# A change to a kernel

A Trainium2 kernel in raw Bass. Each change is traced through the code before it is run; then its result is given, and at the end why.

## The inputs

From the reference program:

~~~python
kernel_name = 'mk_early_fusion_embed_d1_tok_img768_r4_a48635'
~~~

The reference program's inputs, by name, type and shape:

~~~text
x: float32 [64, 3, 64, 64]
x_txt: int32 [64, 32]
fside_BS_position: float32 [64, 32]
fside_BS_age: float32 [64, 32]
itok_BS_0_3: int32 [64, 32]
L0_tok_gamma: float32 [768]
L0_tok_beta: float32 [768]
L0_tok_W_proj: float32 [192, 768]
L0_tok_b_proj: float32 [192]
L0_txt_token_emb: float32 [8000, 192]
L0_txt_seg_emb: float32 [4, 192]
L0_txt_w_age: float32 [1, 191]
L0_txt_b_age: float32 [1, 191]
L0_txt_w0_age: float32 [1, 1]
L0_txt_b0_age: float32 [1, 1]
L0_txt_w_abs: float32 [1, 191]
L0_txt_b_abs: float32 [1, 191]
L0_txt_w0_abs: float32 [1, 1]
L0_txt_b0_abs: float32 [1, 1]
L0_txt_alpha_age: float32 []
L0_txt_alpha_abs: float32 []
L0_txt_alpha_seg: float32 []
L0_attn_bm_in_w: float32 [384, 192]
L0_attn_bm_in_b: float32 [384]
L0_attn_bm_out_w: float32 [192, 192]
L0_attn_bm_out_b: float32 [192]
L0_attn_m_in_w: float32 [768, 192]
L0_attn_m_conv_w: float32 [384, 4]
L0_attn_m_conv_b: float32 [384]
L0_attn_m_xproj_w: float32 [44, 384]
L0_attn_m_dt_w: float32 [384, 12]
L0_attn_m_dt_b: float32 [384]
L0_attn_m_A_log: float32 [384, 16]
L0_attn_m_D: float32 [384]
L0_attn_m_out_w: float32 [192, 384]
L0_attn_ln_g: float32 [192]
L0_attn_ln_b: float32 [192]
L0_ffn_router_w: float32 [8, 192]
L0_ffn_Wg: float32 [8, 768, 192]
L0_ffn_Wu: float32 [8, 768, 192]
L0_ffn_Wd: float32 [8, 192, 768]
~~~

## The kernel

This version passes the check below. Parts that the changes do not touch are left out, as marked.

~~~python
from contextlib import ExitStack
import math
import concourse.bass as bass
from concourse import mybir
F32 = mybir.dt.float32
BF16 = mybir.dt.bfloat16
I32 = mybir.dt.int32
F16 = mybir.dt.float16
ALU = mybir.AluOpType
ACT = mybir.ActivationFunctionType
AX = mybir.AxisListType
B, L, LI, LT = 64, 48, 16, 32
D, DI, NS, R = 192, 384, 16, 12
KH = D // 2
PD = 768
CB = 8
NCH = B // CB
T = CB * L
NT = T // 128
NC = DI // 128
NG = 4
# ... lines 22 to 24 left out
NRING = 4
HALF = GN // 2
AHEAD = 2
KC = 3
EPS = 1e-5
E, HF = 8, 768
NTOK = B * L
NTT = NTOK // 128
NJ = 2 * NTT + E - 1
# ... lines 34 to 50 left out
def build_mamba(nc, a, dram, ident, logits, sem):
    with ExitStack() as ctx:
# ... lines 53 to 61 left out
        w2t = sb("w2t", [128, NC, D])
# ... lines 63 to 101 left out
        xT = sb("xT", [KH + 1, 2, CB, L])
# ... lines 103 to 109 left out
        ring = sb("ring", [128, NRING, GN, T])
# ... lines 111 to 116 left out
        x1 = sb("x1", [128, NT, D])
# ... lines 118 to 126 left out
        outw = ring[0:KH, 2, :, :].rearrange("p n t -> p (n t)")[:, 0:2 * DI].rearrange("p (j o) -> p j o", j=2)
        bmoT = ring[0:KH, 3, :, :].rearrange("p n t -> p (n t)")[:, 0:2 * D].rearrange("p (j o) -> p j o", j=2)
# ... lines 129 to 133 left out
        py = pb("py", [128, 512])
# ... lines 135 to 144 left out
        set_act = sem("setup_act")
# ... lines 146 to 150 left out
        crep_in = [sem(f"c_spread{i}") for i in range(NG)]
        da_ok = sem("decay_ready")
        dtu_ok = sem("step_times_input")
        dbu_ok = sem("dbu_ready")
# ... lines 155 to 173 left out
        fv = Steps(sem("front_dve"), "pstat paggr pneg res1 res2 res3 clamp img txt1 txt2 txt3 hstat haggr x1")
        fp = Steps(sem("front_pool"), "scaled theta turn round")
        fa = Steps(sem("front_act"), "lnp rsp sin lin lnh rsh")
# ... lines 177 to 231 left out
        def pool_keep(gp, c):
            gp.wait_ge(fv.sem, fv.after("x1", c))
# ... lines 234 to 240 left out
        def act_keep(act, c):
            act.wait_ge(fv.sem, fv.after("x1", c))
            wait(act, qfree, QJ * (c - 1) + 2)
            act.activation(x1[:], x1_new[:], ACT.Copy).then_inc(x1_ok, 1)
        def pe_img(pe, c):
            pe.wait_ge(patch_in, 32 * c + 32)
            wait(pe, qfree, QJ * (c - 2) + 2)
            for k in range(PD // 128):
                mm = pe.matmul(pq[:, 0:D], pT[:, k, :], gw[:, k, :], start=(k == 0), stop=(k == PD // 128 - 1))
            mm.then_inc(img_ps, 1)
# ... lines 251 to 301 left out
        def act_sin(act, c):
            act.wait_ge(fv.sem, fv.after("paggr", c))
            wait(act, fv.sem, fv.after("img", c - 1))
# ... lines 305 to 313 left out
            act.activation(resid[:, :, :, D - 1:D], theta[:, :, :, D - 1:D], ACT.Copy).then_inc(fa.sem, 1)
        def dve_embed(v, c):
            v.wait_ge(img_ps, c + 1)
            wait(v, fv.sem, fv.after("img", c - 1))
            v.wait_ge(fv.sem, fv.after("pneg", c))
            v.scalar_tensor_tensor(img_t[:], proj_sum[:], pneg[:], pq[:, 0:D], ALU.mult, ALU.add).then_inc(img_sb, 1)
            v.wait_ge(img_sb, c + 1)
            v.wait_ge(fa.sem, fa.after("rsp", c))
            wait(v, fv.sem, fv.after("x1", c - 1))
            wait(v, hb_next_ok, c)
            v.scalar_tensor_tensor(h_new[:, 0, :], img_t[:], prs[:, 1:2], proj_bias[:], ALU.mult, ALU.add).then_inc(fv.sem, 1)
            v.wait_ge(fa.sem, fa.after("lin", c))
            v.wait_ge(rows_in, 64 * c + 64)
            for t in range(2):
                o = v.scalar_tensor_tensor(h_new[:, 1 + t, :], resid[:, 0, t, :], am[:, 0:1], tok_rows[:, t, :], ALU.mult, ALU.add)
            o.then_inc(fv.sem, 1)
            v.wait_ge(fv.sem, fv.after("txt1", c))
            for t in range(2):
                o = v.scalar_tensor_tensor(h_new[:, 1 + t, :], resid[:, 1, t, :], am[:, 1:2], h_new[:, 1 + t, :], ALU.mult, ALU.add)
            o.then_inc(fv.sem, 1)
            v.wait_ge(fv.sem, fv.after("txt2", c))
            for t in range(2):
                o = v.scalar_tensor_tensor(h_new[:, 1 + t, :], seg_rows[:, t, :], alpha[:, 2:3], h_new[:, 1 + t, :], ALU.mult, ALU.add)
            o.then_inc(fv.sem, 1)
            v.wait_ge(fv.sem, fv.after("txt3", c))
            for t in range(NT):
                o = v.bn_stats(hst[:, t, :], h_new[:, t, :])
            o.then_inc(fv.sem, 1)
            v.wait_ge(fv.sem, fv.after("hstat", c))
            wait(v, fa.sem, fa.after("lnh", c - 1))
            wait(v, fv.sem, fv.after("x1", c - 1))
            alone(v)
            for t in range(NT):
                o = v.bn_aggr(hmv[:, t, :], hst[:, t, :])
            o.then_inc(fv.sem, 1)
        def act_embed_rs(act, c):
            act.wait_ge(fv.sem, fv.after("haggr", c))
            act.activation(hrs[:, 0, :], hmv[:, :, 1], ACT.Ln, bias=eps[:]).then_inc(fa.sem, 1)
            act.wait_ge(fa.sem, fa.after("lnh", c))
            act.activation(hrs[:, 1, :], hrs[:, 0, :], ACT.Exp, scale=-0.5).then_inc(fa.sem, 1)
        def dve_x1(v, c):
            v.wait_ge(fa.sem, fa.after("rsh", c))
            v.wait_ge(fv.sem, fv.after("haggr", c))
            wait(v, x1_ok, c)
            if not isinstance(c, int) or c > 0:
                wait(v, full[JOB["xT1"][0]], nfull[JOB["xT1"][0]] * (c - 1) + JOB["xT1"][1] + 1)
            for t in range(NT):
                o = v.tensor_scalar(x1_new[:, t, :], h_new[:, t, :], hmv[:, t, 0:1], hrs[:, 1, t:t + 1], ALU.subtract, ALU.mult)
            o.then_inc(fv.sem, 1)
        def pe_xT(pe, c):
            pe.wait_ge(fv.sem, fv.after("x1", c))
            for k in range(2):
                p = job_start(pe, f"xT{k}", c)
                for t in range(NT):
                    mm = pe.transpose(p[0:KH, 128 * t:128 * t + 128], x1_new[:, t, k * KH:(k + 1) * KH], ident[:])
                mm.then_inc(jsem(f"xT{k}", "full"), 1)
        def act_xT(act, c):
            if not isinstance(c, int) or c > 0:
                wait(act, full[JOB[f"xz1_{2 * NC - 1}"][0]], nfull[JOB[f"xz1_{2 * NC - 1}"][0]] * (c - 1) + JOB[f"xz1_{2 * NC - 1}"][1] + 1)
                wait(act, full[JOB[f"xz1_{2 * NC - 2}"][0]], nfull[JOB[f"xz1_{2 * NC - 2}"][0]] * (c - 1) + JOB[f"xz1_{2 * NC - 2}"][1] + 1)
            for k in range(2):
                p = job_wait(act, f"xT{k}", c)
                act.activation(xT[0:KH, k, :, 0:LI], p[0:KH, 0:128].rearrange("p (b l) -> p b l", b=CB), ACT.Copy)
                o = act.activation(xT[0:KH, k, :, LI:L], p[0:KH, 128:T].rearrange("p (b l) -> p b l", b=CB), ACT.Copy)
                o.then_inc(jsem(f"xT{k}", "free"), 1)
# ... lines 379 to 384 stand in the diff
                    rows = KH + k
                    mm = pe.matmul(p[:, 0:T], wxz[0:rows, d, k, 128 * o:128 * o + 128], xT[0:rows, k].rearrange("p b l -> p (b l)"), start=(k == 0), stop=(k == 1))
                mm.then_inc(jsem(f"xz{d}_{o}", "full"), 1)
        def act_xz(act, c, d, tiles):
            e = 2 * c + d
            if tiles[0] >= NC:
                wait(act, gated, NC * (e - 2) + tiles[-1] - NC + 1)
            else:
                wait(act, dv.sem, dv.after("r", e - 1))
            for o in tiles:
                p = job_wait(act, f"xz{d}_{o}", c)
                if o < NC:
                    out = xc[:, o, :, KC:KC + L]
                    op = act.activation(out, p[:, 0:T].rearrange("p (b l) -> p b l", b=CB), ACT.Copy)
                else:
                    op = act.activation(zs[:, d, o - NC, :], p[:, 0:T], ACT.Copy)
                op.then_inc(jsem(f"xz{d}_{o}", "free"), 1)
        def pe_conv(pe, c, d, tiles):
            for o in tiles:
                job_read(pe, f"xz{d}_{o}", c)
                p = job_start(pe, f"cv{d}_{o}", c)
                for k in range(KC + 1):
                    at = k if d == 0 else 2 * KC - k
                    mm = pe.matmul(p[:, 0:T], tap_diag[:, o, k, :], xc[:, o, :, at:at + L], start=(k == 0), stop=(k == KC))
                mm.then_inc(jsem(f"cv{d}_{o}", "full"), 1)
        def act_conv(act, c, d):
            e = 2 * c + d
            p = job_wait(act, f"cv{d}_0", c)
            wait(act, dv.sem, dv.after("dt", e - 1))
            act.activation(ea[:, 0, :], p[:, 0:T], ACT.Identity, bias=cb[:, 0:1]).then_inc(jsem(f"cv{d}_0", "free"), 1)
        def act_silu(act, c, d):
            e = 2 * c + d
            act.preload_act_table_set("silu_and_others")
            if not isinstance(c, int) or c < NCH:
                job_read(act, f"cv{d}_0", c)
                wait(act, y_ok, UD * (e - 1))
                act.activation(u[:, d, 0], ea[:, 0], ACT.Silu).then_inc(ds.sem, 1)
                for o in range(1, NC):
                    p = job_wait(act, f"cv{d}_{o}", c)
                    act.activation(u[:, d, o], p[:, 0:T], ACT.Silu, bias=cb[:, o:o + 1]).then_inc(jsem(f"cv{d}_{o}", "free"), 1)
            if not isinstance(e, int) or e > 0:
                before = (c, 0) if d == 1 else (c - 1, 1)
                job_read(act, f"xz{before[1]}_{2 * NC - 1}", before[0])
                job_read(act, f"xz{before[1]}_{2 * NC - 2}", before[0])
                act.activation(zs[:, 1 - d], zs[:, 1 - d], ACT.Silu).then_inc(zs_ok, 1)
            act.preload_act_table_set("natural_log_exp_and_others")
        def pe_bc(pe, c, d):
            e = 2 * c + d
            pe.wait_ge(ds.sem, ds.after("silu", e))
            for o in range(1, NC):
                job_read(pe, f"cv{d}_{o}", c)
            p = job_start(pe, f"bc{d}", c)
            for i in range(NC):
                mm = pe.matmul(p[0:2 * NS + R, 0:T], xpw[:, i, :], u[:, d, i, :], start=(i == 0), stop=(i == NC - 1))
            mm.then_inc(jsem(f"bc{d}", "full"), 1)
        def act_bc(act, c, d):
            e = 2 * c + d
            p = job_wait(act, f"bc{d}", c)
            wait(act, bc_out, 16 * e)
            act.activation(proj[:], p[0:2 * NS + R, 0:T], ACT.Copy).then_inc(jsem(f"bc{d}", "free"), 1)
        def sp_bc(sp, c, d):
# ... lines 446 to 448 left out
            for ng in range(NG):
                wait(sp, brep_in[ng], 16 * (e - 1))
                alone(sp)
                wait(sp, crep_in[ng], 16 * (e - 1))
# ... lines 453 to 485 left out
        def dve_steps(v, c, d):
            e = 2 * c + d
            v.wait_ge(ds.sem, ds.after("ln", e))
            v.scalar_tensor_tensor(dt_[:, d], dtu[:, d], 0.0, dt_[:, d], ALU.max, ALU.add).then_inc(dv.sem, 1)
            v.wait_ge(ds.sem, ds.after("w", e))
            err = ea[:].rearrange("p o (b l) -> p (o b) l", l=L)
            v.scalar_tensor_tensor(err, one_plus, -1.0, err, ALU.add, ALU.subtract).then_inc(dv.sem, 1)
            v.wait_ge(dv.sem, dv.after("r", e))
            v.tensor_tensor(dt_[:, d], dt_[:, d], ea[:], ALU.subtract).then_inc(dv.sem, 1)
        def sp_spread(sp, c, d, ng, which):
            e = 2 * c + d
            wait(sp, bc_out, 16 * (e + 1))
            alone(sp)
            last_use = UD * (e - 1) + UD - NG + ng + 1
            if which == "B":
                wait(sp, dbu_ok, last_use)
            else:
                wait(sp, hc_ok, 2 * last_use)
            alone(sp)
            dst, landed, at = (brep, brep_in, 0) if which == "B" else (crep, crep_in, NS)
            src = dram["bc"][d, at + GN * ng:at + GN * ng + GN, :].rearrange("n t -> (n t)").partition_broadcast(128)
            sp.dma_start(dst[:, ng].rearrange("p n t -> p (n t)"), src).then_inc(landed[ng], 16)
        def unit(w):
            d, r = divmod(w, UD)
            o, ng = divmod(r, NG)
            return d, o, ng
        def half_of(t, i):
            return t[:, HALF * i:HALF * i + HALF].rearrange("p n t -> p (n t)")
        def act_decay(act, c, w):
            d, o, ng = unit(w)
            act.wait_ge(dv.sem, dv.after("dt", 2 * c + d))
            lo = 1 if d == 0 else 0
            src = dt_[:, d, o, :].rearrange("p (b l) -> p b l", b=CB)[:, :, lo:lo + L - 1]
            for i in range(2):
                H = 2 * (U2 * c + w) + i
                wait(act, hc_ok, H - 1)
                x0 = states[i][:, 0:HALF * T].rearrange("p (n b l) -> p n b l", n=HALF, b=CB)
                start = states[i][:, 0:HALF * T].rearrange("p (m l) -> p m l", l=L)[:, :, (L - 1) * d:(L - 1) * d + 1]
                act.activation(start, zero_cols[:].unsqueeze(2), ACT.Copy)
                for k in range(HALF):
                    n = ng * GN + HALF * i + k
                    op = act.activation(x0[:, k, :, lo:lo + L - 1], src, ACT.Exp, scale=aneg[:, o, n:n + 1])
                op.then_inc(da_ok, 1)
        def pool_input(gp, c, w):
            d, o, ng = unit(w)
            e, U = 2 * c + d, U2 * c + w
            gp.wait_ge(dv.sem, dv.after("dt", e))
            if ng == 0:
                gp.tensor_tensor(dtu[:, d, o, :], dt_[:, d, o, :], u[:, d, o, :], ALU.mult).then_inc(dtu_ok, 1)
                gp.wait_ge(dtu_ok, NC * e + o + 1)
            if isinstance(c, int) and c == 0 and w == 1:
                gp.wait_ge(dbu_ok, 1)
            gp.wait_ge(brep_in[ng], 16 * (e + 1))
            wait(gp, y_ok, U + 1 - NRING)
            wait(gp, scan_ok, 2 * (U - AHEAD) + 1)
            gp.tensor_tensor(ring[:, w % NRING], dtu[:, d, o, :].unsqueeze(1).to_broadcast([128, GN, T]), brep[:, ng], ALU.mult).then_inc(dbu_ok, 1)
        def dve_input(v):
            v.wait_ge(dv.sem, dv.after("dt", 0))
# ... lines 544 to 560 stand in the diff
            d, o, ng = unit(w)
            e, U = 2 * c + d, U2 * c + w
            if ng == 0:
                wait(pe, y_sb, NC * e + o)
            for i in range(GN):
                if i % HALF == 0:
                    pe.wait_ge(hc_ok, 2 * U + i // HALF + 1)
                mm = pe.matmul(py[:, 0:T], ident[:], ring[:, w % NRING, i, :], start=(ng == 0 and i == 0), stop=False)
            if ng == NG - 1:
                mm = pe.matmul(py[:, 0:T], skip_diag[:, o, :], u[:, d, o, :], start=False, stop=True)
            mm.then_inc(y_ok, 1)
        def act_y(act, c, d, o):
            wait(act, qfull, QJ * (c - 1) + 2)
            act.wait_ge(filled, 32)
            act.wait_ge(y_ok, U2 * c + UD * d + NG * (o + 1))
            for lo, hi in ((0, LI), (LI, L)):
                yv = py[:, 0:T].rearrange("p (b l) -> p b l", b=CB)[:, :, lo:hi]
                op = act.activation(yg[:, d, o, CB * lo:CB * hi].rearrange("p (b l) -> p b l", b=CB), yv, ACT.Copy)
            op.then_inc(y_sb, 1)
        def pool_gate(gp, c, d, o):
            e = 2 * c + d
            gp.wait_ge(zs_ok, e + 1)
            gp.wait_ge(y_sb, NC * e + o + 1)
            for lo, hi in ((0, LI), (LI, L)):
                zv = zs[:, d, o, :].rearrange("p (b l) -> p b l", b=CB)[:, :, lo:hi]
                yv = yg[:, d, o, CB * lo:CB * hi].rearrange("p (b l) -> p b l", b=CB)
                op = gp.tensor_tensor(yv, yv, zv, ALU.mult)
            op.then_inc(gated, 1)
        def pe_out(pe, c, tiles):
            pe.wait_ge(gated, NC * (2 * c + 2))
            wait(pe, qfree, QJ * c + tiles[0] // 2)
            for t in tiles:
                at = D * (t % 2)
                for i in range(2 * NC):
                    pe.matmul(pq[:, at:at + D], yg[:, i // NC, i % NC, 128 * t:128 * t + 128], w2t[:, i % NC, :], start=(i == 0), stop=False)
                mm = pe.matmul(pq[:, at:at + D], ones[0:1, :], outb[:], start=False, stop=True)
            mm.then_inc(qfull, 1)
        def dve_out(v, c, tiles):
            if tiles[0] == 0:
                v.wait_ge(x1_ok, c + 1)
                wait(v, h2_out, 16 * c)
            v.wait_ge(qfull, QJ * c + tiles[0] // 2 + 1)
            n = len(tiles)
            v.tensor_tensor(h2[:, tiles[0]:tiles[0] + n, :], pq[:, 0:n * D].rearrange("p (t k) -> p t k", k=D), x1[:, tiles[0]:tiles[0] + n, :], ALU.add).then_inc(qfree, 1)
        def dve_stat(v, c):
            v.wait_ge(qfree, QJ * c + 2)
            for t in range(NT):
                o = v.bn_stats(qst[:, t, :], h2[:, t, :])
            o.then_inc(qv.sem, 1)
            v.wait_ge(qv.sem, qv.after("stat", c))
            alone(v)
            for t in range(NT):
                o = v.bn_aggr(qmv[:, t, :], qst[:, t, :])
            o.then_inc(qv.sem, 1)
        def act_rs(act, c):
            act.wait_ge(qv.sem, qv.after("aggr", c))
            act.activation(qrs[:, 0, :], qmv[:, :, 1], ACT.Ln, bias=eps[:]).then_inc(qa.sem, 1)
            act.wait_ge(qa.sem, qa.after("ln", c))
            act.activation(qrs[:, 1, :], qrs[:, 0, :], ACT.Exp, scale=-0.5).then_inc(qa.sem, 1)
# ... lines 620 to 648 left out
            wait(eng, x3_out, 32 * c)
            wait(eng, qfull, QJ * (c - 1) + 4)
            alone(eng)
            for t in range(NT):
                o = eng.tensor_scalar(x3[:, t, :], h2[:, t, :], qmv[:, t, 0:1], qrs[:, 1, t:t + 1], ALU.subtract, ALU.mult)
            o.then_inc(qp.sem, 1)
        def sp_store(sp, c, what):
            if what == "h2":
                sp.wait_ge(qp.sem, qp.after("h2", c))
            else:
                sp.wait_ge(qp.sem, qp.after("x3", c))
            alone(sp)
            rows, src, done = (dram["out"], h2, h2_out) if what == "h2" else (dram["x3"][:, 0:D], x3, x3_out)
            sp.dma_start(rows_of(rows, c), src[:]).then_inc(done, 16)
            if what == "x3":
                sp.dma_start(rows_of(dram["x3"][:, D:XR], c), x3[:, :, 128:D]).then_inc(x3_out, 16)
        def rows_of(table, c):
            return table[0:NTOK, :].rearrange("(p c t) d -> c p t d", c=NCH, t=NT)[bass.ds(c, 1)].rearrange("a p t d -> p (a t) d")
        def pe_x3T(pe, c, k):
            pe.wait_ge(qp.sem, qp.after("x3", c))
            wait(pe, qfree, QJ * c + 2 + k)
            if k == 0:
                pe.wait_ge(img_sb, min(c + 3, NCH) if isinstance(c, int) else c + 3)
            for t in range(NT):
                mm = pe.transpose(pq[0:KH, 128 * t:128 * t + 128], x3[:, t, k * KH:(k + 1) * KH], ident[:])
            mm.then_inc(qfull, 1)
        def act_x3T(act, c, k):
            act.wait_ge(qfull, QJ * c + 3 + k)
            if k == 0:
                act.wait_ge(fv.sem, fv.after("clamp", min(c + 2, NCH - 1) if isinstance(c, int) else c + 2))
            act.activation(x3T[:, k, :], pq[0:KH, 0:T], ACT.Copy).then_inc(qfree, 1)
        def pe_router(pe, c):
            wait(pe, qfree, QJ * c + 4)
            for t in range(NT):
                for k in range(2):
                    mm = pe.matmul(pq[:, E * t:E * t + E], x3T[:, k, 128 * t:128 * t + 128], rw[:, k, :], start=(k == 0), stop=(k == 1))
            mm.then_inc(qfull, 1)
        def dve_router(v, c):
            v.wait_ge(qfull, QJ * c + QJ)
            v.tensor_copy(logits[:, bass.ds(NT * c, NT), :].rearrange("p t e -> p (t e)"), pq[:, 0:NT * E]).then_inc(qfree, 1)
        block = ctx.enter_context(nc.Block())
        fold_loads = [(bm_in.rearrange("p d j k -> p (d j k)"), a["bm_in"]), (inT.rearrange("p j o -> p (j o)"), a["inT"])]
        tau_loads = [
            (w_tau[:].rearrange("p s k -> p (s k)"), a["w_tau"].partition_broadcast(128)),
            (b_tau[:].rearrange("p s k -> p (s k)"), a["b_tau"].partition_broadcast(128)),
            (alpha[:], a["alpha"].partition_broadcast(128)),
        ]
        proj_loads = [(tgam, a["tgam"]), (projT.rearrange("p k o -> p (k o)"), a["projT"]), (tbet, a["tbet"]), (projb, a["projb"])]
        loads = [
            (cw[:].rearrange("p o k -> p (o k)"), a["cw"]), (cb[:], a["cb"]), (dskip[:], a["dskip"]),
            (aneg[:].rearrange("p o n -> p (o n)"), a["a_log"]),
            (outw.rearrange("p j o -> p (j o)"), a["outw"]), (bmoT.rearrange("p j o -> p (j o)"), a["bmoT"]),
            (xpw[:, :, 0:2 * NS], a["xpw_bc"].rearrange("p (i k) -> p i k", i=NC) if len(a["xpw_bc"].shape) == 2 else a["xpw_bc"]),
            (xpw[:, :, 2 * NS:2 * NS + R], a["xpw_dt"].rearrange("p (i k) -> p i k", i=NC) if len(a["xpw_dt"].shape) == 2 else a["xpw_dt"]),
            (dtw[2 * NS:2 * NS + R, :], a["dtw"]), (dtb[:], a["dtb"]),
            (outb[:], a["outb"]), (ln_g[:], a["ln_g"].partition_broadcast(128)), (ln_b[:], a["ln_b"].partition_broadcast(128)),
            (rw[:].rearrange("p k e -> p (k e)"), a["rw"]),
        ]
# ... lines 707 to 712 stand in the diff
            sp.dma_start(ids[:], a["ids"][0:1].rearrange("a p k -> p (a k)")).then_inc(ids_in, 16)
            sp.dma_start(taus[:], a["taus"][0:1].rearrange("a p k -> p (a k)")).then_inc(ids_in, 16)
            sp.dma_start(ptok[:], a["p_tok"][0:1].rearrange("a p k -> p (a k)")).then_inc(patch_in, 16)
            for dst, src in fold_loads:
                sp.dma_start(dst, src).then_inc(fold_in, 16)
            for dst, src in loads:
                sp.dma_start(dst, src).then_inc(w_in, 16)
        def act_loads(act):
            for dst, src in proj_loads:
                act.dma_start(dst, src).then_inc(proj_in, 16)
            act.dma_start(pT[:].rearrange("p k t -> p (k t)"), a["p_T"][0:1].rearrange("a p k -> p (a k)")).then_inc(patch_in, 16)
        def pool_setup(gp):
            gp.memset(ones[:], 1.0)
            gp.memset(ident[:], 0.0).then_inc(set_pool, 1)
            gp.memset(spare, 0.0).then_inc(set_pool, 1)
            gp.wait_ge(set_pool, 2)
            gp.affine_select(out=ident[:], in_=ident[:], compare_op=ALU.not_equal, fill=1.0, base=0, pattern=[[-1, 128]], channel_multiplier=1).then_inc(set_pool, 1)
        def dve_setup(v):
            v.memset(xc[:].rearrange("p o b l -> p (o b l)"), 0.0)
            v.memset(zero_cols[:], 0.0)
            v.memset(xT[KH:KH + 1].rearrange("p k b l -> p (k b l)"), 1.0)
            v.memset(eps[:], EPS)
            v.memset(halfpi[:], math.pi / 2)
            v.memset(mask[:], 1.0).then_inc(set_dve, 1)
            v.wait_ge(set_dve, 1)
            for q in range(4):
                o = v.memset(mask[LT * q:LT * q + 5, :], 0.0)
            o.then_inc(set_dve, 1)
            v.wait_ge(set_dve, 2)
            v.wait_ge(proj_in, 16 * len(proj_loads))
            for k in range(PD // 128):
                v.tensor_scalar(gw[:, k, :], projT[:, k, :], tgam[:, k:k + 1], None, ALU.mult)
            v.wait_ge(set_pool, 3)
            for k in range(PD // 128):
                o = v.tensor_scalar(betas[:, k, :], ones[:], tbet[:, k:k + 1], None, ALU.mult)
            o.then_inc(set_dve, 1)
            v.wait_ge(tau_in, 16 * len(tau_loads))
            v.tensor_scalar(am[:], alpha[:, 0:2], mask[:], None, ALU.mult)
        def dve_diagonals(v):
            v.wait_ge(w_in, LOADED)
            v.wait_ge(set_pool, 3)
            for o in range(NC):
                v.tensor_scalar(skip_diag[:, o, :], ident[:], dskip[:, o:o + 1], None, ALU.mult)
                for k in range(KC + 1):
                    v.tensor_scalar(tap_diag[:, o, k, :], ident[:], cw[:, o, k:k + 1], None, ALU.mult)
        def dve_negate(v):
            v.wait_ge(set_act, 2)
            v.tensor_scalar(aneg[:], aneg[:], -1.0, None, ALU.mult).then_inc(set_dve, 1)
            v.wait_ge(set_dve, 4)
        def pe_fold_in(pe, some):
            for i in some:
                d, k, h = GROUPS[i]
                if i >= len(banks):
                    pe.wait_ge(set_act, group_out(i - len(banks)))
                for j in range(2):
                    mm = pe.matmul(banks[i % len(banks)][0:KH + k, 0:DI], bm_in[:, d, j, KH * k:KH * (k + 1) + k], inT[:, j, DI * h:DI * h + DI], start=(j == 0), stop=(j == 1))
                mm.then_inc(set_pe, 1)
        def group_out(i):
            return i + 3
        def act_fold_in(act, some):
            for i in some:
                d, k, h = GROUPS[i]
                act.wait_ge(set_pe, i + 2)
                act.activation(wxz[0:KH + k, d, k, DI * h:DI * h + DI], banks[i % len(banks)][0:KH + k, 0:DI], ACT.Copy).then_inc(set_act, 1)
        def pe_setup(pe):
            pe.wait_ge(proj_in, 16 * len(proj_loads))
            pe.wait_ge(set_dve, 3)
            pe.wait_ge(set_pool, 3)
            for k in range(PD // 128):
                pe.matmul(pf[1][:, 0:D], ones[:], gw[:, k, :], start=(k == 0), stop=(k == PD // 128 - 1))
            for k in range(PD // 128):
                pe.matmul(pf[0][:, 0:D], betas[:, k, :], projT[:, k, :], start=(k == 0), stop=False)
# ... lines 785 to 791 stand in the diff
            act.preload_act_table_set("natural_log_exp_and_others")
            act.wait_ge(set_pe, 1)
            act.activation(proj_sum[:], pf[1][:, 0:D], ACT.Copy)
            act.activation(proj_bias[:], pf[0][:, 0:D], ACT.Copy).then_inc(set_act, 1)
# ... lines 796 to 827 stand in the diff
        def plan(c, first, last, fetch):
            slots = [[] for _ in range(U2)]
            def put(stage, at, chunk, k):
                for w, names in stage.items():
                    if 0 <= at + w < U2:
                        slots[at + w] += [(s, chunk, k) for s in names]
            spread = [[] for _ in range(U2)]
            for d in range(2):
                for which, at in SPREAD.items():
                    for ng in range(NG):
                        w = UD * d + at + ng
                        if w >= 0:
                            spread[w].append(("spread", c, (d, ng, which)))
                        elif not last:
                            spread[w + U2].append(("spread", c + 1, (d, ng, which)))
            taken = [[] for _ in range(U2)]
            for step in ("y_out", "gate"):
                for d in range(2):
                    for o in range(NC):
                        w = UD * d + NG * o + (TAKEN if step == "y_out" else GATES[d][o])
                        if w < U2:
                            taken[w].append((step, c, (d, o)))
                        elif not first:
                            taken[w - U2].append((step, c - 1, (d, o)))
            put(DIR, 0, c, 1)
            if not first:
                put(BACK, 0, c - 1, 0)
            put(KEEP, 0, c, 0)
            if first:
                put({0: FETCH[10] + FETCH[14] + FETCH[19] + FETCH[23]}, 0, 1, 0)
            if fetch:
                put(FETCH, 0, c + 2, 0)
            if last:
                slots[UD + 2].append(("silu", c + 1, 0))
            else:
                put(FRONT, 0, c + 1, 0)
                put(DIR, UD, c + 1, 0)
                put(DIR, U2, c + 1, 1)
            for w in range(U2):
                if w + AHEAD < U2:
                    yield "ahead", c, w + AHEAD
                elif not last:
                    yield "ahead", c + 1, w + AHEAD - U2
                yield "scan", c, w
                if w + 1 < U2:
                    yield "decay", c, w + 1
                elif not last:
                    yield "decay", c + 1, 0
                yield from spread[w]
                if w:
                    yield "sum", c, w - 1
                elif not first:
                    yield "sum", c - 1, U2 - 1
                yield from taken[w]
                yield from slots[w]
        def in_order(stage, c, k):
            return [(s, c, k) for w in sorted(stage) for s in stage[w]]
        def early():
            yield "pstat", 0, 0
            yield "phase", 0, 0
            yield "rows", 0, 0
            yield "turns", 0, 0
            yield "reduce", 0, 0
            yield "diagonals", 0, 0
            yield "sin", 0, 0
            yield "rest", 0, 0
            for step in ("embed", "embed_rs", "x1", "negate", "xT", "xT_out"):
                yield step, 0, 0
        def prologue():
            gates = ("z01", "z01_out", "z2", "z2_out")
            direction = list(in_order(DIR, 0, 0))
            yield from [step for step in direction if step[0] not in gates]
            yield "fold_out", 0, 0
            for which, at in SPREAD.items():
                for ng in range(NG):
                    if at + ng < 0:
                        yield "spread", 0, (0, ng, which)
            yield "input", 0, 0
            for w in range(1, AHEAD):
                yield "ahead", 0, w
            yield "decay", 0, 0
            yield from [step for step in direction if step[0] in gates]
            yield from in_order({w: DIR[w] for w in DIR if w < 0}, 0, 1)
        def epilogue():
            c = NCH - 1
            yield "sum", c, U2 - 1
            yield "y_out", c, (1, NC - 1)
            yield "gate", c, (1, NC - 1)
            yield from in_order(BACK, c, 0)
        def at_start(c):
            return isinstance(c, int) and c == 0
        def at_end(c):
            return isinstance(c, int) and c == NCH - 1
        def run(eng, steps, plan_steps):
            for what, c, k in plan_steps:
                if what in steps:
                    steps[what](eng, c, k)
        def program(eng, steps):
            run(eng, steps, early())
            set_up(eng)
# ... lines 928 to 934 stand in the diff
            run(eng, steps, epilogue())
        @block.sync
        def _(sp):
            sp_setup(sp)
            sp.wait_ge(set_pool, 3)
            sp.dma_start(dram["x3"][NTOK:NTOK + 128, :], spare).then_inc(filled, 16)
            sp.dma_start(dram["out"][NTOK:NTOK + 128, :], spare[:, 0:D]).then_inc(filled, 16)
            program(sp, {
                "load": lambda e, c, k: sp_load(e, c),
                "h2": lambda e, c, k: sp_store(e, c, "h2"),
                "x3": lambda e, c, k: sp_store(e, c, "x3"),
                "bc_store": lambda e, c, d: sp_bc(e, c, d),
                "spread": lambda e, c, k: sp_spread(e, c, *k),
            })
            sp.wait_ge(h2_out, 16 * NCH)
            sp.wait_ge(x3_out, 32 * NCH)
            sp.wait_ge(filled, 32)
        @block.gpsimd
        def _(gp):
            pool_setup(gp)
            gp.wait_ge(tau_in, 16 * len(tau_loads))
            program(gp, {
                "rows": lambda e, c, k: pool_rows(e, c),
                "phase": lambda e, c, k: pool_phase(e, c),
                "turns": lambda e, c, k: None if at_start(c) else whole_turns(e, c),
                "keep": lambda e, c, k: pool_keep(e, c),
                "kept": lambda e, c, k: pool_kept(e, c),
                "ahead": pool_input,
                "gate": lambda e, c, k: pool_gate(e, c, *k),
                "h2_norm": lambda e, c, k: None if at_end(c) else scale_h2(e, c),
                "h2": lambda e, c, k: None if at_end(c) else gain_h2(e, c),
                "x3": lambda e, c, k: None if at_end(c) else norm_x3(e, c),
            })
        @block.scalar
        def _(act):
            act_setup(act)
            program(act, {
                "rest": lambda e, c, k: act_rest(e),
                "fold_out": lambda e, c, k: act_w2t(e),
                "sin": lambda e, c, k: act_sin(e, c),
                "embed_rs": lambda e, c, k: act_embed_rs(e, c),
                "xT_out": lambda e, c, k: act_xT(e, c),
                "keep_x1": lambda e, c, k: act_keep(e, c),
                "x01_out": lambda e, c, d: act_xz(e, c, d, (0, 1)),
                "x2_out": lambda e, c, d: act_xz(e, c, d, (2,)),
                "z01_out": lambda e, c, d: act_xz(e, c, d, (3, 4)),
                "z2_out": lambda e, c, d: act_xz(e, c, d, (5,)),
                "conv0_out": act_conv,
                "silu": act_silu, "bc_out": act_bc,
                "dt01_out": lambda e, c, d: act_dt(e, c, d, (0, 1)),
                "dt2_out": lambda e, c, d: act_dt(e, c, d, (2,)),
                "softplus": act_log,
                "plus": act_plus,
                "decay": act_decay,
                "y_out": lambda e, c, k: act_y(e, c, *k),
                "rs": lambda e, c, k: act_rs(e, c),
                "rs3": lambda e, c, k: act_rs3(e, c),
                "x3T0_out": lambda e, c, k: act_x3T(e, c, 0),
                "x3T1_out": lambda e, c, k: act_x3T(e, c, 1),
            })
        @block.vector
        def _(v):
            dve_setup(v)
            program(v, {
                "pstat": lambda e, c, k: dve_patch_stats(e, c),
                "turns": lambda e, c, k: whole_turns(e, c) if at_start(c) else None,
                "reduce": lambda e, c, k: dve_reduce(e, c),
                "diagonals": lambda e, c, k: dve_diagonals(e),
                "negate": lambda e, c, k: dve_negate(e),
                "embed": lambda e, c, k: (e.wait_ge(set_act, 1) if at_start(c) else None, dve_embed(e, c)),
                "x1": lambda e, c, k: dve_x1(e, c),
# ... lines 1006 to 1017 left out
        def _(pe):
            pe_setup(pe)
            program(pe, {
                "img": lambda e, c, k: pe_img(e, c),
                "fold_out": lambda e, c, k: pe_fold_out(e),
                "xT": lambda e, c, k: pe_xT(e, c),
# ... lines 1024 to 1039 left out
def build_experts(nc, a, dram, ident, logits, sem):
    with ExitStack() as ctx:
# ... lines 1042 to 1143 left out
        KT = HF // 128
# ... lines 1145 to 1163 left out
        def act_xT(act, j, b):
            act.wait_ge(xt_ps, j + 1)
            wait(act, gu_ok, j - 1)
            act.activation(xsT[:, b].rearrange("p k t -> p (k t)"), xps[:, 0:256], ACT.Copy).then_inc(xt_sb, 1)
# ... lines 1168 to 1173 left out
        def pe_gu(pe, j, b, n, e):
# ... lines 1175 to 1181 left out
            for lo, hi in pieces:
                for i in range(2):
                    rows = slice(64 * i, 64 * i + 64)
                    mm = pe.matmul(gate_up[i][:, lo:hi], xsT[rows, b, 1, :], rest[rows, b, lo:hi], start=False, stop=True)
            mm.then_inc(gu_ok, 1)
# ... lines 1187 to 1194 left out
        def pe_hT(pe, j):
            pe.wait_ge(hid_ok, j + 1)
            wait(pe, ht_sb, j)
            for k in range(KT):
                mm = pe.transpose(hps[:, 128 * k:128 * k + 128], hid[:, 128 * k:128 * k + 128], ident[:])
            mm.then_inc(ht_ps, 1)
        def act_hT(act, j, b):
            act.wait_ge(ht_ps, j + 1)
            wait(act, y_ps, j - 1)
            act.activation(hidT[:, b, :], hps[:, 0:HF], ACT.Copy).then_inc(ht_sb, 1)
        def pe_down(pe, j, b, e):
            pe.wait_ge(ht_sb, j + 1)
            wait(pe, y_sb, j)
            for k in range(KT):
                mm = pe.matmul(yps[:, 0:D], hidT[:, b, 128 * k:128 * k + 128], wd[:, bass.ds(e, 1), k, :].rearrange("p a n -> p (a n)"), start=(k == 0), stop=(k == KT - 1))
            mm.then_inc(y_ps, 1)
# ... lines 1211 to 1315 left out
        def all_tiles(eng, step, last):
            for j in range(HEAD):
                step(j, j % 2, j // 2, j % 4)
            with eng.Fori(0, (NJ - HEAD - 1) // 4) as i:
# ... lines 1320 to 1323 left out
        def _(sp):
# ... lines 1325 to 1343 left out
            with sp.Fori(0, (NJ - HEAD - 1) // 4) as i:
# ... lines 1345 to 1406 left out
        def _(pe):
# ... lines 1408 to 1411 left out
            for k in range(2):
                pe.wait_ge(rv.sem, rv.after(f"row{k}", 0))
                for t in range(NTT):
                    mm = pe.matmul(cnt[:, 0:NJ], is_row[:, k, t, :], id_tile[:, k, t, :], start=(k == 0 and t == 0), stop=(k == 1 and t == NTT - 1))
            mm.then_inc(rt_t, 1)
# ... lines 1417 to 1434 left out
            with pe.Fori(0, (NJ - HEAD - 1) // 4) as i:
# ... lines 1436 to 1439 left out
INPUTS = ["p_tok", "p_T", "ids", "taus", "tok_emb", "seg_emb", "w_tau", "b_tau", "alpha", "projT", "tgam", "tbet", "projb",
          "bm_in", "inT", "outw", "bmoT", "xpw_bc", "xpw_dt", "dtw", "dtb", "cw", "cb", "dskip", "a_log",
          "outb", "ln_g", "ln_b", "rw", "w13", "w13_rest", "wd"]
def fusion_block(nc, a, out):
    dram = {
        "x3": nc.dram_tensor("x3_scratch", [NTOK + 128, XW], F32, kind="Internal").ap(),
# ... lines 1446 to 1448 left out
    with ExitStack() as ctx:
        def sem(name):
            return ctx.enter_context(nc.semaphore(name))
        ident = ctx.enter_context(nc.sbuf_tensor("ident", [128, 128], F32))
# ... lines 1453 to 1455 left out
def lay_out(f):
    import numpy as np
    def rows(x, p):
        x = x.reshape(-1, p, *x.shape[1:])
        return np.moveaxis(x, 1, 0).reshape(p, -1)
    patches = f["x"].reshape(B, 3, 4, 16, 4, 16).transpose(0, 2, 4, 3, 5, 1).reshape(NCH, 128, PD)
    def texts(x):
        return x.reshape(NCH, 2, 128)
    xpw = f["L0_attn_m_xproj_w"].T
    row = lambda n: f[n].reshape(1, -1)
    column = lambda n, p: rows(f[n].reshape(-1, 1), p)
    a = {
        "p_tok": patches,
        "p_T": patches.reshape(NCH, 128, PD // 128, 128).transpose(0, 3, 2, 1).reshape(NCH, 128, PD),
# ... lines 1470 to 1475 left out
        "projT": rows(f["L0_tok_W_proj"].T, 128), "tgam": column("L0_tok_gamma", 128), "tbet": column("L0_tok_beta", 128),
        "projb": row("L0_tok_b_proj"),
        "bm_in": rows(np.concatenate([f["L0_attn_bm_in_w"], f["L0_attn_bm_in_b"].reshape(-1, 1)], 1), KH), "inT": rows(f["L0_attn_m_in_w"].T, KH),
        "outw": rows(f["L0_attn_m_out_w"], KH), "bmoT": rows(f["L0_attn_bm_out_w"].T, KH),
        "xpw_bc": rows(xpw[:, R:], 128).reshape(128, NC, 2 * NS), "xpw_dt": rows(xpw[:, :R], 128).reshape(128, NC, R),
        "dtw": f["L0_attn_m_dt_w"].T, "dtb": column("L0_attn_m_dt_b", 128),
        "cw": rows(f["L0_attn_m_conv_w"], 128), "cb": column("L0_attn_m_conv_b", 128),
        "dskip": column("L0_attn_m_D", 128), "a_log": rows(f["L0_attn_m_A_log"], 128),
        "outb": row("L0_attn_bm_out_b"), "ln_g": row("L0_attn_ln_g"), "ln_b": row("L0_attn_ln_b"),
        "rw": rows(f["L0_ffn_router_w"].T, KH),
# ... lines 1486 to 1490 left out
def kernel(**inputs):
# ... lines 1492 to 1500 left out
    y = np.asarray(r.results[0]["out_tokens"])[:NTOK].reshape(128, NCH, NT, D).transpose(1, 0, 2, 3)
    image = y[:, :, 0].reshape(NCH, CB, LI, D)
    text = y[:, :, 1:].transpose(0, 2, 1, 3).reshape(NCH, CB, LT, D)
    return np.concatenate([image, text], 2).reshape(B, L, D)
~~~

## The check

Each version is built for the chip and then run in the instruction-level simulator with its race detector on. The run must end, and the outputs must be finite and agree with the reference within bounds. A version can fail by a data race, a semaphore race, a deadlock, NaN or inf, wrong values, a read of memory that it has not written, or a refusal by the build. The simulator fills memory that was never written with NaN and refuses most reads of bytes that still belong to an earlier tile. The race detector takes semaphore waits and drains, with what follows from them, as order. Queue order serves between TensorE's matmuls and transposes, except in the row-tile case below; on another engine it does not order a compute instruction's write after an earlier compute instruction's read, whatever the distance. It also counts as data races, when nothing orders them, two engines on one PSUM bank and 32-partition quadrant, reads included; two matmuls from different row tiles of one tiling mode into one bank and quadrant; and two Pool instructions in which different Q7 cores both read or both write the same 16 partitions, the cores being counted from each operand's start partition. A wait on an engine's compute instruction covers its earlier compute instructions. Most reads of SBUF or PSUM bytes last written under another tensor's name are refused, padding included.

## Change 1, to the kernel above

~~~diff
--- before.py
+++ after.py
@@ -379,6 +379,8 @@
         def pe_xz(pe, c, d, tiles):
             if tiles[0] == 0:
                 job_read(pe, "xT1", c)
+                if at_start(c) and d == 1:
+                    pe.wait_ge(set_act, len(GROUPS) + 3)
             for o in tiles:
                 p = job_start(pe, f"xz{d}_{o}", c)
                 for k in range(2):
@@ -544,17 +546,19 @@
             v.tensor_tensor(dtu[:, 0, 0, :], dt_[:, 0, 0, :], u[:, 0, 0, :], ALU.mult).then_inc(dtu_ok, 1)
             v.wait_ge(dtu_ok, 1)
             v.wait_ge(brep_in[0], 16)
+            v.wait_ge(set_act, len(GROUPS) + 3)
             v.tensor_tensor(ring[:, 0], dtu[:, 0, 0, :].unsqueeze(1).to_broadcast([128, GN, T]), brep[:, 0], ALU.mult).then_inc(dbu_ok, 1)
         def dve_scan(v, c, w):
             d, o, ng = unit(w)
             e, U = 2 * c + d, U2 * c + w
             v.wait_ge(dbu_ok, U + 1)
-            v.wait_ge(crep_in[ng], 16 * (e + 1))
             for i in range(2):
                 h, x = states[i][:, 0:HALF * T], half_of(ring[:, w % NRING], i)
                 h_in, x_in = (h, x) if d == 0 else (h[:, ::-1], x[:, ::-1])
                 v.wait_ge(da_ok, 2 * U + i + 1)
                 v.tensor_tensor_scan(h_in, h_in, x_in, 0.0, ALU.mult, ALU.add).then_inc(scan_ok, 1)
+                if i == 0:
+                    v.wait_ge(crep_in[ng], 16 * (e + 1))
                 v.wait_ge(scan_ok, 2 * U + i + 1)
                 v.tensor_tensor(x, h, half_of(crep[:, ng], i), ALU.mult).then_inc(hc_ok, 1)
         def pe_sum(pe, c, w):
@@ -707,6 +711,8 @@
         LOADED = 16 * len(loads)
         banks = [py] + [s[:, 512 * i:512 * i + 512] for s in states for i in range(2)]
         GROUPS = [(d, k, h) for d in range(2) for h in range(2) for k in range(2)]
+        SOON = range(len(GROUPS) // 2)
+        LATE = range(len(GROUPS) // 2, len(GROUPS))
         def sp_setup(sp):
             for dst, src in tau_loads:
                 sp.dma_start(dst, src).then_inc(tau_in, 16)
@@ -785,7 +791,7 @@
             pe.matmul(pf[0][:, 0:D], ones[0:1, :], projb, start=False, stop=True).then_inc(set_pe, 1)
             pe_img(pe, 0)
             pe.wait_ge(fold_in, 16 * len(fold_loads))
-            pe_fold_in(pe, range(len(GROUPS)))
+            pe_fold_in(pe, SOON)
             pe.wait_ge(set_act, 1)
         def act_setup(act):
             act_loads(act)
@@ -796,32 +802,36 @@
         def act_rest(act):
             act.wait_ge(w_in, LOADED)
             act.activation(aneg[:], aneg[:], ACT.Exp).then_inc(set_act, 1)
-            act_fold_in(act, range(len(GROUPS)))
+            act_fold_in(act, SOON)
         def pe_fold_out(pe):
+            pe_fold_in(pe, LATE)
             for i in range(NC):
+                n = len(GROUPS) + i
+                pe.wait_ge(set_act, group_out(n - len(banks)))
                 for j in range(2):
-                    mm = pe.matmul(banks[i][:, 0:D], outw[:, j, 128 * i:128 * i + 128], bmoT[:, j, :], start=(j == 0), stop=(j == 1))
+                    mm = pe.matmul(banks[n % len(banks)][:, 0:D], outw[:, j, 128 * i:128 * i + 128], bmoT[:, j, :], start=(j == 0), stop=(j == 1))
             mm.then_inc(set_pe, 1)
         def act_w2t(act):
+            act_fold_in(act, LATE)
             act.wait_ge(set_pe, len(GROUPS) + 2)
             for i in range(NC):
-                op = act.activation(w2t[:, i, :], banks[i][:, 0:D], ACT.Copy)
+                op = act.activation(w2t[:, i, :], banks[(len(GROUPS) + i) % len(banks)][:, 0:D], ACT.Copy)
             op.then_inc(set_act, 1)
             act.wait_ge(set_act, len(GROUPS) + 3)
         def set_up(eng):
             eng.wait_ge(set_dve, 4)
-            eng.wait_ge(set_act, len(GROUPS) + 2)
+            eng.wait_ge(set_act, group_out(SOON[-1]))
             eng.wait_ge(set_pool, 3)
             eng.wait_ge(w_in, LOADED)
         FETCH = {10: ["load"], 14: ["pstat"], 19: ["phase"], 23: ["turns"]}
-        FRONT = {2: ["reduce"], 3: ["rows"], 6: ["sin"], 7: ["img", "embed", "embed_rs"], 9: ["x1"], 10: ["xT", "xT_out"]}
+        FRONT = {2: ["reduce"], 3: ["rows"], 6: ["sin"], 7: ["img", "embed", "embed_rs"], 8: ["x1"], 10: ["xT", "xT_out"]}
         DIR = {-1: ["x01", "x01_out"], 0: ["x2", "conv0", "x2_out"], 1: ["conv0_out", "conv12"], 2: ["silu"],
                4: ["bc", "bc_out"], 5: ["bc_store", "dt01", "dt01_out"], 6: ["dt2"], 7: ["dt2_out"], 8: ["z01", "softplus", "plus"],
                9: ["steps", "z01_out", "z2"], 10: ["z2_out"]}
         BACK = {2: ["out01"], 3: ["out01_add"], 4: ["out2"], 5: ["out2_add"], 6: ["rs"], 7: ["h2_norm"], 11: ["h2"],
                 14: ["stat3"], 15: ["rs3"], 16: ["x3"], 18: ["x3T0"], 19: ["x3T0_out"], 20: ["x3T1"], 21: ["x3T1_out"],
                 22: ["router"], 23: ["logits"]}
-        KEEP = {5: ["keep"], 8: ["keep_x1"], 12: ["kept"]}
+        KEEP = {5: ["keep"], 7: ["keep_x1"], 12: ["kept"]}
         TAKEN = NG
         GATES = [[TAKEN + 2] * NC, [TAKEN + 2, TAKEN + 2, TAKEN + 1]]
         SPREAD = {"B": -6, "C": -3}
@@ -928,7 +938,7 @@
             run(eng, steps, prologue())
             run(eng, steps, plan(0, True, False, True))
             run(eng, steps, plan(1, False, False, True))
-            with eng.Fori(2, NCH - 2) as c:
+            for c in range(2, NCH - 2):
                 run(eng, steps, plan(c, False, False, True))
             run(eng, steps, plan(NCH - 2, False, False, False))
             run(eng, steps, plan(NCH - 1, False, True, False))
~~~

### Trace

1. The diff in order.
 - `pe_xz`: adds a wait `set_act >= len(GROUPS) + 3` for chunk 0, d = 1, first tiles (wxz).
 - `dve_input`: the same wait before the write of `ring[:, 0]`.
 - `dve_scan`: the `crep_in[ng]` wait moves behind the first scan.
 - `SOON`/`LATE`: the eight groups are split 0..3 and 4..7. `pe_setup` and `act_rest` do SOON. `pe_fold_out` and `act_w2t` do LATE, then w2t through rotating banks.
 - `set_up`: waits for `group_out(3)` instead of 10.
 - FRONT `x1` goes 9 to 8; KEEP `keep_x1` goes 8 to 7.
 - `eng.Fori(2, NCH - 2)` becomes a Python `range`, so c is 2..5 as integers.

2. Semaphore counts of the fold. `act_setup` brings `set_act` to 1, the Exp of `aneg` to 2, and group i to i+3 (`group_out`). `set_pe` is 1 after setup and i+2 after group i. SOON ends at `set_act` 6 and `set_pe` 5. LATE ends at 10 and 9. The last w2t matmul makes `set_pe` 10 = `len(GROUPS) + 2`, which `act_w2t` awaits. The last copy makes `set_act` 11 = `len(GROUPS) + 3`. All constants agree, and each semaphore has one incrementing engine.

3. Bank reuse. `banks` has five entries: py, then two halves of each state. Groups 0..3 take banks 0..3 and group 4 takes bank 4 fresh. Groups 5, 6, 7 take banks 0, 1, 2 after `group_out(0..2)` = 3, 4, 5. In `pe_fold_out`, n = 8, 9, 10 take banks 3, 4, 0 after `group_out(3)`, `group_out(4)`, `group_out(5)` = 6, 7, 8. Each wait is for the ACT copy that last read that bank. Could ACT still read a bank that PE writes? ACT may be on groups 6 and 7, banks 1 and 2, while PE writes 3, 4 and 0. No bank is shared. `act_w2t` reads `(8 + i) % 5` = 3, 4, 0, matching the writer.

4. Can the split deadlock? PE issues LATE with waits already met by SOON (3, 4, 5). It blocks at n = 9 for 7, which ACT supplies after `set_pe >= 6`, given by PE's group 4. ACT reaches `fold_out` after the prologue's direction steps, which need PE and DVE steps before their own `fold_out` or `input`. `dve_input` awaits 11 and nothing in ACT's path to 11 needs `dve_input`. `set_up` needs 6, all produced in `act_setup` and `early`, behind matmuls of `pe_setup`. No cycle.

5. Does anyone read wxz too soon? SOON is d = 0 in GROUPS order `for d ... for h ... for k`, so both h and both k of d = 0 are in place at 6, before the prologue's `xz0` matmuls. The d = 1 halves are read first by `x01` with d = 1 at the prologue's end, behind the new wait for 11. Later `x2`, `z01` and `z2` follow it on PE's queue. LATE writes `wxz[..., d=1, ...]`, bytes disjoint from the d = 0 reads.

6. Do later users of py and the states collide with the delayed fold? `act_decay` follows `act_w2t` and its 11 wait on ACT. Scans need `da_ok` from decay. `pe_sum` into py needs `hc_ok` from scans. All lie after 11.

7. Sources of the delayed matmuls. outw and bmoT are in ring slots 2 and 3; the lines placing bm_in and inT are left out. Ring slot 0 is written by `dve_input` after 11. Slot 1 waits `gp.wait_ge(dbu_ok, 1)`, which comes from that write. Slots 2 and 3 come later on Pool's queue and also wait for `scan_ok`. So every ring slot is guarded. If bm_in sat elsewhere, say in a buffer the prologue fills, it could be lost; no printed line shows that.

8. Could `one_plus` in the prologue overlay the ring or states? `act_xz` waits `dv.after("r", e - 1)` before writing xc, and step r is the reader of `one_plus`. That points to xc, which the fold does not touch.

9. The crep move. The scan reads the state and `ring`, not crep. Both multiplies lie after the wait at i = 0. The next C spread into the same slot waits `hc_ok` for `2 * last_use`, incremented after that wait, so the crep_in increment stays ordered after it.

10. `keep_x1` at 7. `act_keep(c)` needs `qfree >= QJ*(c-1) + 2`. The second increment of chunk c-1 is `out2_add` at slot 5 of plan c, ahead of slot 7 on DVE. For c = 0 the threshold is negative. The wait orders the x1 overwrite after its last reader.

11. `x1` at 8. `dve_x1(c+1)` waits `rsh` from `embed_rs` (ACT slot 7) and `x1_ok >= c+1` from `keep_x1(c)`, now also slot 7 and put before FRONT. Had `keep_x1` stayed at 8 the order would still be solvable, but here it is plainly earlier. Could ACT be stuck before it? The decay issued at w = 7 is for w = 8 and needs `hc_ok` 15 and 16, which is scan 7, ahead of DVE's slot 7. `embed_rs` needs `haggr` from DVE slot 7. The x1_new overwrite is also ordered after the xT1 transposes by the `full` wait.

12. `fv` order: x1(c+1) at 8 is still after `embed` at 7 and before `pstat` of c+2 at 14, so the step counts hold. `xT` at 10 stays after it.

13. The unrolled loop. `run` consumes the generator at once, so c is not captured late. With integers, `min(c + 3, NCH)` for BACK chunks 1..4 gives 4..7, and `min(c + 2, NCH - 1)` gives 3..6, the same as the register expressions. `at_start` and `at_end` are false for chunks 1..6. Prefetch reaches chunk 7. Integer chunks were already used in plans 0, 1, 6 and 7.

14. Weighing. No printed line shows an unordered access, a cycle or a wrong count. The riskiest new access is the LATE matmuls reading bm_in and inT after `set_up`; `v.wait_ge(set_act, len(GROUPS) + 3)` before `ring[:, 0]`, carried to Pool by `dbu_ok`, closes it for the ring. The remaining doubt is the unseen placement of those two operands. The forecast is a pass.

Verdict before the run: it passes the check (chance of passing: 80 in 100).

### Result

The version passed the check. It also gave the right result on a Trainium2 chip.

## Why change 1 passed

A near version failed with a data race:

~~~text
RaceCondition: Single-core race (core 0)
WRITE(ring) without proper synchronization with prior op READ(ring) which is PE instruction #62, but this WRITE is only synchronized with PE instructions through #57.
Prior Instruction I-8842 :  PE Matmult wait:S[setup_act]>=4 out=[dt.float32@states0_set:[[1024, 96], [1, 384]]] in=[dt.float32@ring_set+1920:[[6144, 96], [1, 384]], dt.float32@ring_set+386:[[6144, 96], [1, 96]]] start_tensor_calc=True stop_tensor_calc=False tile_size=(128, 128) tile_position=(0, 0) 
[cut]
~~~

From that version to this one:

~~~diff
--- before.py
+++ after.py
@@ -547,4 +547,5 @@
             v.wait_ge(dtu_ok, 1)
             v.wait_ge(brep_in[0], 16)
+            v.wait_ge(set_act, len(GROUPS) + 3)
             v.tensor_tensor(ring[:, 0], dtu[:, 0, 0, :].unsqueeze(1).to_broadcast([128, GN, T]), brep[:, 0], ALU.mult).then_inc(dbu_ok, 1)
         def dve_scan(v, c, w):
~~~

The place most easily broken is the delayed fold against the first input write. `pe_fold_out` now runs `pe_fold_in(pe, LATE)` late in the prologue, while `dve_input` overwrites `ring[:, 0]`. The near version lacked only `v.wait_ge(set_act, len(GROUPS) + 3)` there.

Its message fits group 6, (d, h, k) = (1, 1, 0). The matmul waits `setup_act` >= 4 = `group_out(1)`, writes bank 1 (`states0`) on 96 partitions, and reads `ring` at 386 and 1920. A slot is a quarter of the 6144-element row, 1536 elements, so 386 lies in slot 0 and 1920 in slot 1. They are the `bm_in` and `inT` operands. The message does not print the writing instruction; `ring[:, 0]` in `dve_input` is likely, ordered only through PE #57, not #62.

With the wait, `set_act` 11 comes from the last w2t copy, after `set_pe` 10, which covers every fold matmul. Slot 1 follows through `gp.wait_ge(dbu_ok, 1)`. The deciding rule, from the message and the check, is that a write needs synchronization after an earlier read on another engine. Before this change `set_up` waited for `set_act` 10, so those reads had ended. This version also ran correctly on the chip; the near version on a chip: not run.

The trace in hindsight. The forecast was right. Step 7 decided it, with steps 2 and 3 for the counts: 11 is the last copy, and slots 1 to 3 inherit the order through `dbu_ok` and the scans. Step 7 left the placement of `bm_in` and `inT` open because those lines are left out; the message now puts the operands in ring slots 0 and 1, exactly what the new wait covers. Step 8 was a guess about `one_plus`, whose placement is not printed. The pass shows no race there in the simulator, without proving the placement.

To carry over. When set-up matmuls are moved later, find every buffer their operands alias and check that its first overwrite waits for a semaphore that covers the last moved matmul, here the later copy's count and not the earlier set-up count.
